# A change to a kernel

A Trainium2 kernel in Tile. Each change is traced through the code before it is run; then its result is given, and at the end why.

## The inputs

From the reference program:

~~~python
kernel_name = 'mk_gps_d1_gnn_r8_0d0820'
~~~

The reference program's inputs, by name, type and shape:

~~~text
x: float32 [1250, 512]
src: int32 [40000]
dst: int32 [40000]
L0_gnn_W1: float32 [512, 1024]
L0_gnn_b1: float32 [1024]
L0_gnn_W2: float32 [1024, 512]
L0_gnn_b2: float32 [512]
L0_gnn_eps: float32 [1]
L0_mix_W_qkv: float32 [1536, 512]
L0_mix_W_out: float32 [512, 512]
L0_mix_b_out: float32 [512]
L0_ffn_router_w: float32 [16, 512]
L0_ffn_router_b: float32 [16]
L0_ffn_w1: float32 [16, 256, 512]
L0_ffn_b1: float32 [16, 256]
L0_ffn_w2: float32 [16, 512, 256]
L0_ffn_b2: float32 [16, 512]
~~~

## The kernel

This version passes the check below. Parts that the changes do not touch are left out, as marked.

~~~python
from contextlib import ExitStack
import concourse.bass as bass
import concourse.tile as tile
from concourse import mybir
from concourse._compat import with_exitstack
F32 = mybir.dt.float32
F32R = mybir.dt.float32r
F16 = mybir.dt.float16
I32 = mybir.dt.int32
U32 = mybir.dt.uint32
AF = mybir.ActivationFunctionType
ALU = mybir.AluOpType
AX = mybir.AxisListType
PSUM = bass.MemoryType.PSUM
DRAM = bass.MemoryType.DRAM
N = 1250
D = 512
HID = 1024
H, DH = 8, 64
E, FF = 16, 256
NE = 40000
LN_EPS = 1e-5
P = 128
NT = (N + P - 1) // P
ROWS = [min(P, N - t * P) for t in range(NT)]
DC = D // P
HC = HID // P
FC = FF // P
HP = H // 2
GROUPS = [(0, 4), (4, 3), (7, 3)]
CHUNKS = [(t * P, sum(ROWS[t:t + n])) for t, n in GROUPS]
WMAX = max(w for _, w in CHUNKS)
PROJ = [(0, 2), (2, 2), (4, 3), (7, 3)]
GIN = [(7, 3), (0, 3), (3, 4)]
ROUTES = [(7, 3), (0, 3), (3, 2), (5, 2)]
GW = 4 * P
XR = 5
BT = 2
EARLY = 4
SQ = (8, 3)
SQUARES = 64
SCALE_AT = 20
WO = 12
VIA = (12, 13)
NCK = (NE + P - 1) // P
TAIL = NE - (NCK - 1) * P
BANK = 51
def window(c):
    part = (c + 0.5) / NCK
    half = 3 + 19 * (part * (1 - part)) ** 0.5
    lo = max(round(c * P * N / NE - half), 0)
    end = min(int((c * P + P - 1) * N / NE + half) + 1, N)
    split_at = GIN[0][0] * P
    for k in list(range(0, split_at, BANK)) + list(range(split_at, N, BANK)):
        if lo + 1 == k:
            lo = k
        elif k == end - 1:
            end = k
    return lo, end - lo
LO, WIDE = zip(*[window(c) for c in range(NCK)])
WIN = max(WIDE)
AG = 4
SLOTS = 27
MAXSLOTS = E + (2 * N - E) // P
PLACES = E * NT
DUMMY = N
XS = 2048.0
@with_exitstack
def gps_layer(ctx: ExitStack, tc: tile.TileContext, x, edges, spans, eye, g_w1, g_b1, g_w2, g_b2, g_eps,
              w_qkv, w_out, b_out, router_w, router_b, e_w1, e_b1, e_w2, e_b2, out):
    nc = tc.nc
    def f32(ap):
        return ap.bitcast(F32)
    def everywhere(ap, n):
        return bass.AP(tensor=ap.tensor, offset=ap.offset, ap=[[0, n], [1, ap.shape[-1]]])
    const = ctx.enter_context(tc.tile_pool(name="const", bufs=1))
    small = ctx.enter_context(tc.tile_pool(name="small", bufs=4))
    dram = ctx.enter_context(tc.tile_pool(name="dram", bufs=1, space=DRAM))
    d_base = dram.tile([2, P, DC, N], F32, name="d_base")
    d_xr = dram.tile([NT * P, D], F32, name="d_xr")
    d_q = dram.tile([2, D, N], F32, name="d_q")
    d_k = dram.tile([2, D, N], F32, name="d_k")
    d_w = dram.tile([2, E, P, 2, DC * FF], F16, name="d_w")
    d_y = dram.tile([N + P, D + E], F32, name="d_y")
    ident = const.tile([P, P], F32, name="ident")
    ln_eps = const.tile([P, 1], F32, name="ln_eps")
    nc.vector.memset(ln_eps, LN_EPS)
    b1 = const.tile([P, HC], F32, name="b1")
    eps1 = const.tile([P, 1], F32, name="eps1")
    flag = const.tile([1, 1], I32, name="flag")
    k_exp = const.tile([P, 1], I32, name="k_exp")
    v_exp = const.tile([P, 1], I32, name="v_exp")
    o_exp = const.tile([P, 1], I32, name="o_exp")
    esquares = const.tile([P, 4, E], F32, name="esquares")
    e_exp = esquares[:, :3].bitcast(I32)
    def layernorm(dst, src, r):
        stats = small.tile([P, nc.vector.BN_STATS_DIM], F32, name="stats")
        nc.vector.bn_stats(stats[:r], src[:r])
        mv = small.tile([P, nc.vector.BN_AGGR_DIM], F32, name="mv")
        nc.vector.bn_aggr(mv[:r], stats[:r])
        rstd = small.tile([P, 1], F32, name="rstd")
        nc.scalar.activation(rstd[:r], mv[:r, 1:2], AF.Sqrt, bias=ln_eps[:r])
        nc.vector.reciprocal(rstd[:r], rstd[:r])
        nc.vector.tensor_scalar(dst[:r], src[:r], mv[:r, 0:1], rstd[:r], op0=ALU.subtract, op1=ALU.mult)
    def transposed(pt, src, r, pe=nc.tensor):
        for c in range(DC):
            pe.transpose(pt[:, c, :r], src[:r, c * P:(c + 1) * P], ident[:r, :r])
    def split(hi, lo, src, sub):
        nc.scalar.copy(hi, src)
        sub.tensor_tensor(lo, src, f32(hi), ALU.subtract)
    def three(ps, terms, pe=nc.tensor, begin=True, end=True):
        n = len(terms)
        for i, ((ah, al), (bh, bl)) in enumerate(terms):
            pe.matmul(ps, ah, bh, start=(begin and i == 0), stop=False)
            pe.matmul(ps, al, bh, start=False, stop=False)
            pe.matmul(ps, ah, bl, start=False, stop=(end and i == n - 1))
    ps1 = ExitStack()
    mmp = ps1.enter_context(tc.tile_pool(name="mmp", bufs=4, space=PSUM))
    avp = ps1.enter_context(tc.tile_pool(name="avp", bufs=2, space=PSUM))
    cntp = ps1.enter_context(tc.tile_pool(name="cntp", bufs=2, space=PSUM))
    def counting():
        split_at = GIN[0][0] * P
        for start, stop in ((split_at, N), (0, split_at)):
            own = [c for c in range(NCK) if LO[c] < stop and LO[c] + WIDE[c] > start]
            parts = []
            for c in own:
                d, end = max(LO[c], start), min(LO[c] + WIDE[c], stop)
                parts.append([])
                while d < end:
                    k = start + (d - start) // BANK * BANK
                    n = min(end, k + BANK) - d
                    parts[-1].append((k, d, n))
                    d += n
            final = {k: c for c, ps in zip(own, parts) for k, d, n in ps}
            banks = {}
            for i, c in enumerate(own):
                if i % AG == 0:
                    n = min(AG, len(own) - i)
                    a4 = ep.tile([P, P, AG], F16, name="a4", bufs=3)
                    nc.vector.tensor_tensor(a4[:, :, :n], io_lo[:, :, :n],
                                            low[:, None, c:c + n].to_broadcast([P, P, n]), ALU.is_equal)
                b = ep.tile([P, NT, WIN], F16, name="b", bufs=7)
                turn = next(onehots)
                turn.tensor_scalar(b[:, :, :WIDE[c]], io_win[:, :, :WIDE[c]], win[:, c:c + 1], None,
                                        op0=ALU.is_equal)
                for k, d, n in parts[i]:
                    new = k not in banks
                    if new:
                        banks[k] = cntp.tile([P, NT, BANK], F32, name="cnt")
                    nc.tensor.matmul(banks[k][:, :, d - k:d - k + n], a4[:, :, i % AG],
                                     b[:, :, d - LO[c]:d - LO[c] + n], start=new, stop=(c == final[k]),
                                     skip_group_check=True)
                    if c == final[k]:
                        w = min(BANK, stop - k)
                        nc.scalar.copy(cts[start][:, :, k - start:k - start + w], banks.pop(k)[:, :, :w])
                yield
    def share(of, on):
        k = 0
        while True:
            k += of
            yield nc.gpsimd if k >= on else nc.vector
            k %= on
    counter = counting()
    onehots = share(0, 1)
    def count(n):
        for _ in range(n):
            next(counter, None)
    keep = ExitStack()
    ctp = keep.enter_context(tc.tile_pool(name="ctp", bufs=1))
    cts = {0: ctp.tile([P, NT, GIN[0][0] * P], F16, name="ct0")}
    x16 = ctp.tile([P, 2, NT, D], F16, name="x16")
    first = ExitStack()
    xop = ExitStack()
    ep = xop.enter_context(tc.tile_pool(name="edges", bufs=1, side="right"))
    cts[GIN[0][0] * P] = ep.tile([P, NT, N - GIN[0][0] * P], F16, name="ct1")
    low = ep.tile([P, NCK], F16, name="low")
    win = ep.tile([P, NCK], F32, name="win")
    io_lo = ep.tile([P, P, AG], F16, name="io_lo")
    io_win = ep.tile([P, NT, WIN], F16, name="io_win")
    wk = first.enter_context(tc.tile_pool(name="wk", bufs=6))
    xo = xop.enter_context(tc.tile_pool(name="xo", bufs=1, side="right"))
    hpool = xop.enter_context(tc.tile_pool(name="heads", bufs=2, side="right"))
    xT = xo.tile([P, 2, DC, N], F32R, name="xT", tag="xo")
    wq = hpool.tile([P, 2, DC, D], F32R, name="wq", tag="head")
    wk_ = hpool.tile([P, 2, DC, D], F32R, name="wk_", tag="head")
    lna = ExitStack()
    lw = lna.enter_context(tc.tile_pool(name="lnw", bufs=2))
    xts = {}
    xns = {}
    stats = {}
    flat = {}
    wts = []
    ALLBUT = {mybir.EngineType.PE, mybir.EngineType.Activation, mybir.EngineType.DVE, mybir.EngineType.Pool,
              mybir.EngineType.SP}
    def load_x(t):
        r = ROWS[t]
        xts[t] = lw.tile([P, D], F32, name="xt", bufs=NT)
        nc.sync.dma_start(xts[t][:r], x[t * P:t * P + r, :])
    def load_w(c0, c):
        st = lw.tile([P, D], F32, name="wst", bufs=4) if c0 < 2 * D else lw.tile([P, D], F32, name="xt", bufs=NT)
        nc.sync.dma_start(st, w_qkv[c * P:(c + 1) * P, c0:c0 + D])
        wts.append(st)
    def weights(w, c, sub, first=False):
        nc.scalar.copy(w[:, 0, c, :], wts[0])
        lo = sub.tensor_tensor(w[:, 1, c, :], wts[0], f32(w[:, 0, c, :]), ALU.subtract)
        if first:
            tc.keep_in_program_order(lo)
        wts.pop(0)
    def square(w, which):
        for c in range(DC):
            junk = lw.tile([P, D], F16, name="junk", bufs=1)
            nc.scalar.activation(junk, f32(w[:, 0, c, :]), AF.Square, accum_out=squares[:, which, c:c + 1])
    def pin(t, ins):
        if t < 2:
            tc.keep_in_program_order(ins)
    def norm_a(t):
        r = ROWS[t]
        sums = small.tile([P, nc.vector.BN_STATS_DIM], F32, name="stats")
        pin(t, nc.vector.bn_stats(sums[:r], xts[t][:r]))
        mv = small.tile([P, nc.vector.BN_AGGR_DIM], F32, name="mv")
        pin(t, nc.vector.bn_aggr(mv[:r], sums[:r]))
        rstd = small.tile([P, 1], F32, name="rstd")
        nc.scalar.activation(rstd[:r], mv[:r, 1:2], AF.Sqrt, bias=ln_eps[:r])
        stats[t] = (mv, rstd)
    def norm_b(t):
        r = ROWS[t]
        mv, rstd = stats.pop(t)
        xns[t] = lw.tile([P, D], F32, name="xn", bufs=7)
        pin(t, nc.vector.reciprocal(rstd[:r], rstd[:r]))
        pin(t, nc.vector.tensor_scalar(xns[t][:r], xts[t][:r], mv[:r, 0:1], rstd[:r], op0=ALU.subtract, op1=ALU.mult))
    def norm_c(t):
        r = ROWS[t]
        flat[t] = mmp.tile([P, DC, P], F32, name="mm")
        transposed(flat[t], xns[t], r)
        nc.scalar.copy(xT[:, 0, :, t * P:t * P + r], flat[t][:, :, :r])
    def norm_d(t):
        r = ROWS[t]
        cols = slice(t * P, t * P + r)
        pt = flat[t]
        pin(t, nc.vector.tensor_tensor(xT[:, 1, :, cols], pt[:, :, :r], f32(xT[:, 0, :, cols]), ALU.subtract))
    def norm_f(t):
        r = ROWS[t]
        cols = slice(t * P, t * P + r)
        pt = flat.pop(t)
        bt = lw.tile([P, DC, P], F32, name="bt")
        nc.scalar.activation(bt[:, :, :r], pt[:, :, :r], AF.Copy, scale=eps1)
        nc.sync.dma_start(d_base[0, :, :, cols], bt[:, :, :r])
    def norm_e(t):
        r = ROWS[t]
        xr = lw.tile([P, D], F32, name="xr")
        nc.gpsimd.tensor_add(xr[:r], xts[t][:r], xns[t][:r])
        nc.gpsimd.tensor_add(xr[:r], xr[:r], bias[:r])
        nc.sync.dma_start(d_xr[t * P:t * P + r, :], xr[:r])
        tc.keep_in_program_order(nc.scalar.activation(x16[:r, 0, t, :], xns[t][:r], AF.Copy, scale=XS))
        nc.vector.scalar_tensor_tensor(x16[:r, 1, t, :], xns.pop(t)[:r], XS, x16[:r, 0, t, :], op0=ALU.mult,
                                       op1=ALU.subtract)
    def load_chunk(n, pool, queue=nc.sync, **kw):
        w, e, i = n // (2 * E), n // 2 % E, n % 2
        st = pool.tile([P, D], F32, name="wst", **kw)
        queue.dma_start(st, (e_w1, e_w2)[w][e].rearrange("p a b -> p (a b)")[:, i * D:(i + 1) * D])
        return e, w, i, st
    def expert_squares(ns, pool, ahead, **kw):
        loaded = [load_chunk(n, pool, **kw) for n in ns[:ahead]]
        for n in list(ns[ahead:]) + [None] * len(loaded):
            if n is not None:
                loaded.append(load_chunk(n, pool, **kw))
            e, w, i, st = loaded.pop(0)
            nc.scalar.activation(st, st, AF.Square, accum_out=esquares[:, 2 * w + i, e:e + 1])
            yield
    with tc.tile_pool(name="prep", bufs=1) as pp:
        ei = pp.tile([P, 2, NCK], I32, name="ei")
        lw_ = pp.tile([P, 2, NCK], F16, name="lw_")
        off = pp.tile([P, NCK], F32, name="off")
        t1 = pp.tile([P, NCK], I32, name="t1")
        t2 = pp.tile([P, NCK], F32, name="t2")
        bias = lw.tile([P, D], F32, name="bias", bufs=1)
        squares = pp.tile([P, 3, DC], F32, name="squares")
        ones32 = pp.tile([P, P], F32, name="ones32")
        bias2 = lw.tile([P, D], F32, name="bias2", tag="xr")
        order = ExitStack()
        if True:
# ... lines 282 to 296 left out
            far = pp.tile([P, 1], F32, name="far")
# ... lines 298 to 303 left out
            pf = avp.tile([1, P], F32, name="pf", tag="pav")
# ... lines 305 to 318 left out
        def edge_values():
            nc.vector.tensor_scalar(t1, ei[:, 0, :], P - 1, None, op0=ALU.bitwise_and)
            nc.vector.tensor_copy(low, t1)
            nc.vector.memset(low[TAIL:, NCK - 1:], -1.0)
            nc.vector.tensor_scalar(t1, ei[:, 0, :], 7, None, op0=ALU.arith_shift_right)
            nc.vector.tensor_copy(t2, t1)
            nc.vector.scalar_tensor_tensor(win, t2, float(WIN), win, op0=ALU.mult, op1=ALU.add)
            nc.vector.scalar_tensor_tensor(win, off, -1e4, win, op0=ALU.mult, op1=ALU.add)
        def exponents(i, n):
            ps = avp.tile([P, n * DC], F32, name="pf", tag="pav")
            nc.tensor.matmul(ps, ones32, squares[:, i:i + n, :].rearrange("p a b -> p (a b)"), start=True, stop=True)
            total = small.tile([P, n], F32, name="total")
            nc.vector.tensor_reduce(total, ps.rearrange("p (a b) -> p a b", a=n), AX.X, ALU.add)
            e = small.tile([P, n], I32, name="exps")
            nc.vector.tensor_scalar(e, total.bitcast(I32), 23, None, op0=ALU.arith_shift_right)
            return e
        def power(dst, e, top, most):
            nc.vector.tensor_scalar(e, e, 1, None, op0=ALU.add)
            nc.vector.tensor_scalar(e, e, 1, None, op0=ALU.arith_shift_right)
            nc.vector.tensor_scalar(e, e, -1, top, op0=ALU.mult, op1=ALU.add)
            nc.vector.tensor_scalar(e, e, most, None, op0=ALU.min)
            nc.vector.tensor_scalar(dst, e, 23, None, op0=ALU.arith_shift_left)
        def key_scale():
            e = exponents(0, 2)
            both = small.tile([P, 1], I32, name="both")
            nc.vector.tensor_tensor(both, e[:, 0:1], e[:, 1:2], ALU.add)
            power(k_exp, both, 273, 250)
            nc.vector.tensor_scalar(o_exp, both, -1, 381, op0=ALU.mult, op1=ALU.add)
        def value_scale():
            e = exponents(2, 1)
            power(v_exp, e, 200, 200)
            nc.vector.tensor_tensor(o_exp, o_exp, e, ALU.subtract)
            nc.vector.tensor_scalar(o_exp, o_exp, 1, 254, op0=ALU.max, op1=ALU.min)
            nc.vector.tensor_scalar(o_exp, o_exp, 23, None, op0=ALU.arith_shift_left)
        def project(w, pr, ci):
            a, n = PROJ[ci][0] * P, sum(ROWS[PROJ[ci][0]:sum(PROJ[ci])])
            ps = mmp.tile([P, WMAX], F32, name="mm")
            m = slice(pr * P, (pr + 1) * P)
            three(ps[:, :n], [((w[:, 0, c, m], w[:, 1, c, m]), (xT[:, 0, c, a:a + n], xT[:, 1, c, a:a + n]))
                              for c in range(DC)])
            return ps
        def projected(ps, dst, scale, pr, ci):
            a, n = PROJ[ci][0] * P, sum(ROWS[PROJ[ci][0]:sum(PROJ[ci])])
            hi = wk.tile([P, WMAX], F32R, name="qhi", tag="wk")
            lo = wk.tile([P, WMAX], F32R, name="qlo", tag="wk")
            nc.scalar.activation(hi[:, :n], ps[:, :n], AF.Copy, scale=scale)
            nc.vector.scalar_tensor_tensor(lo[:, :n], ps[:, :n], scale, f32(hi[:, :n]), op0=ALU.mult, op1=ALU.subtract)
            for i, t in ((0, hi), (1, lo)):
                nc.sync.dma_start(dst[i, pr * P:(pr + 1) * P, a:a + n], f32(t[:, :n]))
# ... lines 368 to 373 left out
        if True:
# ... lines 375 to 387 left out
            for ci in range(len(PROJ)):
                for w, dst, scale in ((wq, d_q, DH ** -0.5), (wk_, d_k, f32(k_exp))):
                    for pr in range(HP):
                        if u == 28:
                            wv = hpool.tile([P, 2, DC, D], F32R, name="wv", tag="head")
# ... lines 393 to 421 left out
                        if u == 6:
                            squaring = expert_squares(range(SQUARES), lw, 3, bufs=4, queue=nc.sync)
                        if u >= 6:
                            squared += 2.4
# ... lines 426 to 436 left out
    vp = att.enter_context(tc.tile_pool(name="vp", bufs=1, reuse_waits="tile"))
    v = vp.tile([P, NT, H, 2 * DH], F32R, name="v")
    v16 = vp.tile([P, NT, H, DH], F16, name="v16")
    rp = att.enter_context(tc.tile_pool(name="rp", bufs=6, reuse_waits="tile"))
    for t in range(NT):
        r = ROWS[t]
        cols = slice(t * P, t * P + r)
        ps = mmp.tile([P, D], F32, name="mm")
# ... lines 445 to 452 left out
    oT = xo.tile([P, 2, HP, N], F32R, name="oT", tag="xo")
    def load_head(h):
        t = hpool.tile([P, 3, N], F32R, name="qk", tag="head")
        rows = slice(h * DH, (h + 1) * DH)
        for i in range(2):
            nc.sync.dma_start(f32(t[i * DH:(i + 1) * DH, 0, :]), d_q[i, rows, :])
            for s in range(2):
                nc.sync.dma_start(f32(t[s * DH:(s + 1) * DH, 1 + i, :]), d_k[i, rows, :])
        return t
    def expert_scales():
        ones32 = wk.tile([P, P], F32, name="ones32", tag="wk")
        nc.gpsimd.memset(ones32, 1.0)
        work = wk.tile([P, 8 + FC, E], F32, name="work", tag="wk")
# ... lines 466 to 470 left out
        ps = mmp.tile([P, 5, E], F32, name="psq", tag="mm")
# ... lines 472 to 487 left out
    onehots = share(0, 1)
    squaring = expert_squares(range(SQUARES, 4 * E), wk, 2, tag="wk")
    units = [(h, ci, m) for h in range(H) for ci in range(len(CHUNKS)) for m in range(NT)]
    heads = {0: load_head(0), 1: load_head(1)}
# ... lines 492 to 494 left out
    def scores(u):
# ... lines 496 to 501 left out
        ps = mmp.tile([P, WMAX], F32, name="mm")
        for i in range(2):
            nc.tensor.matmul(ps[:r, :w], qk[:, 1 + i, m * P:m * P + r], qk[:, 0, a:a + w], start=(i == 0), stop=(i == 1))
        hi = rp.tile([P, WMAX], F32R, name="rhi")
        lo = rp.tile([P, WMAX], F16, name="rlo")
# ... lines 507 to 509 left out
    def attend(u):
# ... lines 511 to 513 left out
        if m == 0:
            pav[u[:2]] = avp.tile([P, WMAX], F32, name="pav")
# ... lines 516 to 523 left out
        if m == NT - 1:
            del pav[u[:2]]
            pr, s = h // 2, h % 2
            if (pr, ci) not in op:
                op[pr, ci] = wk.tile([P, WMAX], F32, name="op", tag="wk")
            o = op[pr, ci]
            tmp = wk.tile([DH, WMAX], F32, name="tmp", tag="wk")
# ... lines 531 to 535 left out
    LOOK = 3
    for i in range(len(units) + LOOK):
# ... lines 538 to 542 left out
        if i % SQ[1] == 0 and i >= SQ[0]:
            next(squaring, None)
        if i == SCALE_AT:
            expert_scales()
    onehots = share(0, 1)
    wo = hpool.tile([P, 2, HP, D], F32R, name="wo", tag="head")
    for c in range(HP):
        st = wk.tile([P, D], F32, name="wst", tag="wk")
# ... lines 551 to 556 left out
    gp = g1.enter_context(tc.tile_pool(name="gp", bufs=1, reuse_waits="tile"))
    g0 = ExitStack()
    gw = g0.enter_context(tc.tile_pool(name="gw", bufs=4, reuse_waits="tile"))
    sw = g0.enter_context(tc.tile_pool(name="sw0", bufs=4, reuse_waits="tile"))
    w1 = gp.tile([P, 2, DC, HID], F32R, name="w1")
    def split_experts(ns, pool, ahead, ve=nc.vector, se=nc.scalar, st_=nc.sync, lag=False):
        loaded = [load_chunk(n, pool, bufs=5) for n in ns[:ahead]]
        for n in list(ns[ahead:]) + [None] * ahead:
# ... lines 565 to 567 left out
            parts = pool.tile([P, 2, D], F16, name="parts", bufs=4)
# ... lines 569 to 590 left out
    def split_some(n):
        for _ in range(n):
            next(splitting, None)
    def gin_weights(gw, w, src):
        st = gw.tile([P, D], F32, name="wst", bufs=5)
        nc.sync.dma_start(st, src)
        split(w[:, 0], w[:, 1], st, nc.vector)
    def span(ci):
        t, n = GIN[ci]
        return t * P, sum(ROWS[t:t + n])
    rT = {}
    hT = {}
    def counts_of(ci):
        a, w = span(ci)
        start = a if ci == 0 else 0
        return cts[start][:, :, a - start:a - start + w]
    def neigh(ci, c, pool, pe=nc.tensor):
        a, w = span(ci)
        ps = pool()
        for s in range(NT):
            for i in range(2):
                pe.matmul(ps[:, :w], x16[:, i, s, c * P:(c + 1) * P], counts_of(ci)[:, s, :],
                          start=(s == 0 and i == 0), stop=(s == NT - 1 and i == 1))
        return ps
    def load_own(ci, c):
        a, w = span(ci)
        bt = gw.tile([P, GW], F32, name="bt", bufs=BT)
        nc.sync.dma_start(bt[:, :w], d_base[bass.ds(stray, 1), :, c, a:a + w].rearrange("a p n -> (a p) n"))
        return bt
    stray = nc.values_load(flag[0:1, 0:1], engines=(mybir.EngineType.SP,), min_val=0, max_val=1,
                           skip_runtime_bounds_check_because="a comparison's outcome")
    rT[0] = gp.tile([P, 2, DC, GW], F32R, name="rT")
    for c in range(DC):
        bt = load_own(0, c)
        w = span(0)[1]
        ps = neigh(0, c, lambda: mmp.tile([P, GW], F32, name="mm"))
        r = gw.tile([P, GW], F32, name="r", tag="gw")
# ... lines 628 to 631 left out
    for t in range(NT):
        r = ROWS[t]
        cols = slice(t * P, t * P + r)
        xr = gw.tile([P, D], F32, name="xr", tag="gw")
        nc.sync.dma_start(xr[:r], d_xr[t * P:t * P + r, :])
        ps = mmp.tile([P, D], F32, name="mm")
# ... lines 638 to 650 left out
    rt = ctx.enter_context(tc.tile_pool(name="rt", bufs=1, side="right", reuse_waits="tile"))
    gw = g2.enter_context(tc.tile_pool(name="gw2", bufs=4, side="right", reuse_waits="tile"))
    g3 = ExitStack()
    g4 = ExitStack()
    sw = g3.enter_context(tc.tile_pool(name="sw", bufs=4, side="right", reuse_waits="tile"))
    hp2 = g3.enter_context(tc.tile_pool(name="hp2", bufs=1, side="right", reuse_waits="tile"))
    nps = g4.enter_context(tc.tile_pool(name="nps", bufs=2, space=PSUM, reuse_waits="tile"))
    tps = g4.enter_context(tc.tile_pool(name="tps", bufs=1, space=PSUM, reuse_waits="tile"))
    lps = g4.enter_context(tc.tile_pool(name="lps", bufs=2, space=PSUM, reuse_waits="tile"))
    tab = g4.enter_context(tc.tile_pool(name="tab", bufs=1, space=PSUM, reuse_waits="tile"))
    hps = g4.enter_context(tc.tile_pool(name="hps", bufs=2, space=PSUM, reuse_waits="tile"))
    w2 = hp2.tile([P, 2, HC, D], F32R, name="w2")
    def iota(shape, pattern, name, base=0, mult=0):
        t = rt.tile(shape, F32, name=name)
        nc.gpsimd.iota(t, pattern=pattern, base=base, channel_multiplier=mult, allow_small_or_imprecise_dtypes=True)
        return t
    rw = rt.tile([P, DC, E], F32, name="rw")
    nc.gpsimd.dma_start(rw, router_w.rearrange("(c p) e -> p c e", p=P))
    valid = rt.tile([P, 1], F32, name="valid")
    colid16 = rt.tile([P, PLACES], F16, name="colid16")
    before = rt.tile([P, P], F16, name="before")
    until = rt.tile([E, E], F16, name="until")
    ones = rt.tile([P, P], F16, name="ones")
    upto = rt.tile([P, E], F16, name="upto0")
    u_exp = rt.tile([P, 2, E], I32, name="u_exp")
    e = rt.tile([P, 3, E], I32, name="e")
    rsum = rt.tile([P, E], F32, name="rsum")
    norms = rt.tile([P, NT, 2], F32, name="norms")
    nc.gpsimd.memset(norms, 0.0)
    rb = rt.tile([P, E], F32, name="rb")
    nc.gpsimd.dma_start(rb, everywhere(router_b, P))
    eb1 = rt.tile([P, E, FC], F32, name="eb1")
    nc.gpsimd.dma_start(eb1, e_b1)
    zero = gw.tile([P, D], F32, name="zero", tag="gw")
# ... lines 685 to 693 left out
    spare = rt.tile([1, P], F16, name="spare")
    nc.gpsimd.iota(spare, pattern=[[1, P]], base=DUMMY, channel_multiplier=0, allow_small_or_imprecise_dtypes=True)
    eb2 = rt.tile([4 * E, D], F32R, name="eb2")
    st = gw.tile([4 * E, D], F32, name="eb2_", tag="gw")
    nc.gpsimd.dma_start(st, bass.AP(tensor=e_b2.tensor, offset=e_b2.offset, ap=[[0, 4], [D, E], [1, D]]))
    ptab = tab.tile([P, PLACES], F32, name="ptab")
    class InOrder:
        def __init__(self, engine):
            self.engine = engine
        def __getattr__(self, name):
            def call(*args, **kwargs):
                return tc.keep_in_program_order(getattr(self.engine, name)(*args, **kwargs))
            return call
    ve, se, te, sy = InOrder(nc.vector), InOrder(nc.scalar), InOrder(nc.tensor), nc.sync
    def set_up():
# ... lines 709 to 723 left out
        ones32 = gw.tile([P, P], F32, name="ones32_", tag="gw")
        nc.gpsimd.memset(ones32, 1.0)
        psum = lps.tile([P, E], F32, name="psum", tag="pl")
# ... lines 727 to 744 left out
    def walk(gens):
        for gen in list(gens):
            if next(gen, True):
                gens.remove(gen)
    def group(fill, then=None):
        nonlocal some
        walk(steps_of)
        some += fill
        while some >= 1:
            next(splitting, None)
            some -= 1
        walk(steps_of)
        if biases and next(biases[0], True):
            biases.pop(0)
        if then:
            steps_of.append(then)
    def convolved(ci, c, ps, bt):
        w = span(ci)[1]
        r = gw.tile([P, GW], F32, name="r", tag="gw")
        ve.scalar_tensor_tensor(r[:, :w], ps[:, :w], 1.0 / XS, bt[:, :w], op0=ALU.mult, op1=ALU.add)
        se.copy(rT[ci][:, 0, c, :w], r[:, :w])
        yield False
        ve.tensor_tensor(rT[ci][:, 1, c, :w], r[:, :w], f32(rT[ci][:, 0, c, :w]), ALU.subtract)
        yield True
    def hid(ci, f, ps):
        w = span(ci)[1]
        h = gw.tile([P, GW], F32, name="h", tag="gw")
        se.activation(h[:, :w], ps[:, :w], AF.Relu, bias=b1[:, f:f + 1])
        se.copy(hT[ci][:, 0, f, :w], h[:, :w])
        yield False
        ve.tensor_tensor(hT[ci][:, 1, f, :w], h[:, :w], f32(hT[ci][:, 0, f, :w]), ALU.subtract)
        yield True
    def load_w2(f):
        st = sw.tile([P, D], F32, name="wst", bufs=5)
        sy.dma_start(st, g_w2[f * P:(f + 1) * P, :])
        return st
    def split_w2(f, st):
        se.copy(w2[:, 0, f, :], st)
        yield False
        ve.tensor_tensor(w2[:, 1, f, :], st, f32(w2[:, 0, f, :]), ALU.subtract)
        yield True
    def hidden(ci, fill):
        w = span(ci)[1]
        hT[ci] = hp2.tile([P, 2, HC, GW], F32R, name="hT")
        r = rT.pop(ci)
        for f in range(HC):
            ps = hps.tile([P, GW], F32, name="ph")
# ... lines 792 to 802 left out
    def neighbours(ci, fill):
        rT[ci] = gp.tile([P, 2, DC, GW], F32R, name="rT")
        loaded = [load_own(ci, 0)]
        for c in range(DC):
            if c + 1 < DC:
                loaded.append(load_own(ci, c + 1))
            ps = neigh(ci, c, lambda: nps.tile([P, GW], F32, name="pn"), te)
            spare_bank[0] = hps
            if loaded_w2:
                steps_of.append(split_w2(*loaded_w2.pop(0)))
            group(fill, convolved(ci, c, ps, loaded.pop(0)))
    spare_bank = [None]
    loaded_w2 = []
    def load_xr(t):
        r = ROWS[t]
        xrs[t] = gw.tile([P, D], F32, name="xr2", bufs=XR)
        if r < P:
            nc.gpsimd.memset(xrs[t], 0.0)
        sy.dma_start(xrs[t][:r], d_xr[t * P:t * P + r, :])
    bulk = []
    def tokens(ci, t, fill):
# ... lines 824 to 826 left out
        ps = nps.tile([P, D], F32, name="pn")
# ... lines 828 to 836 left out
    def normed(t, ps):
# ... lines 838 to 843 left out
        stats = small.tile([P, nc.vector.BN_STATS_DIM], F32, name="stats")
        ve.bn_stats(stats[:r], xr[:r])
        mv = small.tile([P, nc.vector.BN_AGGR_DIM], F32, name="mv")
# ... lines 847 to 856 left out
        pt = tps.tile([P, DC, P], F32, name="pt")
        transposed(pt, xr, P, te)
        yield False
        yT = gw.tile([P, DC, P], F32, name="yT", tag="gw")
# ... lines 861 to 867 left out
        if t == t0:
            lgs[ri] = (lps.tile([P, 3, E], F32, name="pl"), rt.tile([P, 3, E], F32, name="lg", bufs=2),
                       rt.tile([P, 3, 8], F32, name="top", bufs=2), rt.tile([P, 3, 8], U32, name="at", bufs=2))
# ... lines 871 to 877 left out
        y = gw.tile([P, D], F32, name="y", tag="gw")
# ... lines 879 to 887 left out
    def route(ri):
# ... lines 889 to 892 left out
        who = rt.tile([P, 3, 2], F32, name="who", bufs=2)
        ve.tensor_copy(who[:, :n], at[:, :n, :2])
        pick = rt.tile([P, 3, 2, E], F32, name="pick", bufs=2)
# ... lines 896 to 901 left out
        both = rt.tile([P, 3, E], F16, name="both", bufs=2)
        ve.tensor_tensor(both[:, :n], pick[:, :n, 0, :], pick[:, :n, 1, :], ALU.add)
        low = rt.tile([P, 3], F32, name="low_", bufs=2)
        ve.tensor_scalar(low[:, :n], top[:, :n, 0], -1.0, None, op0=ALU.mult)
        yield False
        total = rt.tile([P, 3], F32, name="total", bufs=2)
# ... lines 908 to 910 left out
        pr = lps.tile([P, 3, E], F32, name="pl")
        for t in range(n):
            te.matmul(pr[:, t, :], before, both[:, t, :], start=True, stop=False)
            te.matmul(pr[:, t, :], ones, upto, start=False, stop=True)
            more = rt.tile([P, E], F16, name="upto", bufs=3)
# ... lines 916 to 919 left out
        mine = rt.tile([P, 3, 2, E], F32, name="mine", bufs=2)
        ve.tensor_tensor(mine[:, :n], pick[:, :n], pr[:, :n, None, :].to_broadcast([P, n, 2, E]), ALU.mult)
        rank = rt.tile([P, 6], F32, name="rank", bufs=2)
        ve.tensor_reduce(rank[:, :k], mine[:, :n].rearrange("p t k e -> p (t k) e"), AX.X, ALU.add)
        ge = rt.tile([P, 6, NT - 1], F32, name="ge", bufs=2)
        ve.tensor_tensor(ge[:, :k], rank[:, :k, None].to_broadcast([P, k, NT - 1]),
                         steps[:, None, :].to_broadcast([P, k, NT - 1]), ALU.is_ge)
        block = rt.tile([P, 6], F32, name="block", bufs=2)
        ve.tensor_reduce(block[:, :k], ge[:, :k], AX.X, ALU.add)
        col = rt.tile([P, 6], F32, name="col", bufs=2)
# ... lines 930 to 932 left out
        diff = rt.tile([P, 3, 2], F32, name="diff", bufs=2)
# ... lines 934 to 937 left out
        def gates():
            ve.reciprocal(total[:, :n], total[:, :n])
            full = rt.tile([P, 3, 2, E], F32, name="full", bufs=3)
# ... lines 941 to 955 left out
        place = rt.tile([P, 6, P], F16, name="place")
        made = []
        for j in range(k):
            ve.tensor_scalar(place[:, j, :], colid16[:, :P], rank[:, j:j + 1], None, op0=ALU.is_equal)
            told = rt.tile([P, PLACES], F16, name="told", bufs=4)
# ... lines 961 to 973 left out
    def bias2(t, twice):
        nonlocal turning
        r = ROWS[t]
        parts = rt.tile([P, 4, E], F32R, name="parts", bufs=3)
# ... lines 978 to 983 left out
        pg = (mps or tps).tile([4 * E, P], F32, name="pg", tag="mht" if mps else "pt")
        te.transpose(pg, f32(parts).rearrange("p a e -> p (a e)"), ident)
        yield False
        gT = rt.tile([4 * E, P], F32R, name="gT", bufs=2)
# ... lines 988 to 990 left out
        pb = pool.tile([P, D], F32, name="pb", tag=("my", "mh")[t % 2] if mps else "pn" if pool is nps else "ph")
# ... lines 992 to 997 left out
    for ci in range(len(GIN)):
# ... lines 999 to 1005 left out
        for t in range(GIN[ci][0], sum(GIN[ci])):
            if ci == 2 and t == 3:
                g1.close()
                keep.close()
                mp = ctx.enter_context(tc.tile_pool(name="mp", bufs=1, reuse_waits="tile"))
                ew1 = mp.tile([P, E, 2, DC * FF], F16, name="ew1")
# ... lines 1012 to 1023 left out
    mp2 = ctx.enter_context(tc.tile_pool(name="mp2", bufs=1, reuse_waits="tile"))
    ews = (ew1, mp2.tile([P, E, 2, DC * FF], F16, name="ew2"))
# ... lines 1026 to 1031 left out
    pc = lps.tile([E, 1], F32, name="pc", tag="pl")
    nc.tensor.matmul(pc, upto, ones[:, :1], start=True, stop=True)
    more = rt.tile([E, NT - 1], F32, name="more")
    nc.vector.tensor_scalar(more, steps[:E], pc, None, op0=ALU.is_lt)
    blocks = rt.tile([E, 1], F16, name="blocks")
    nblocks = rt.tile([E, 1], F32, name="nblocks")
    nc.vector.tensor_reduce(nblocks, more, AX.X, ALU.add)
    nc.vector.tensor_scalar_add(blocks, nblocks, 1.0)
    skip = rt.tile([E, 1], F16, name="skip")
    nc.vector.tensor_scalar(skip, nblocks, -1.0, float(NT - 1), op0=ALU.mult, op1=ALU.add)
    pe = lps.tile([E, 1], F32, name="pe", tag="pl")
    nc.tensor.matmul(pe, until, blocks, start=True, stop=True)
    done = rt.tile([E, MAXSLOTS], F16, name="done")
    nc.vector.tensor_scalar(done, colid[:E, :MAXSLOTS], pe, None, op0=ALU.is_ge)
    pw = lps.tile([1, 2 * MAXSLOTS + 1], F32, name="pw", tag="pl")
# ... lines 1047 to 1049 left out
    whoi = rt.tile([1, 2 * MAXSLOTS + 1], I32, name="whoi")
    nc.vector.tensor_scalar(whoi[:, :MAXSLOTS], pw[:, :MAXSLOTS], float(E - 1), None, op0=ALU.min)
    blk = rt.tile([1, MAXSLOTS], F32, name="blk")
# ... lines 1053 to 1055 left out
    node = rt.tile([P, PLACES + 1], U32, name="node")
    known = nc.vector.tensor_copy(node[:, :PLACES], ptab)
    nc.vector.tensor_copy(node[:, PLACES:], dummy)
    mw = ctx.enter_context(tc.tile_pool(name="mw", bufs=2, reuse_waits="tile"))
# ... lines 1060 to 1062 left out
    def slots(ids, begun=None):
# ... lines 1064 to 1066 left out
        def fetch(s):
            k = min(s, E - 1)
            e = 0
            if s:
# ... lines 1071 to 1077 left out
                at = mw.tile([P, 1], U32, name="at", bufs=8)
# ... lines 1079 to 1082 left out
            g = mw.tile([P, D + E], F32, name="g", bufs=6)
# ... lines 1084 to 1089 left out
        def turn(s):
            g, e, k = st[s]
            pt = mps.tile([P, DC, P], F32, name="mt")
            transposed(pt, g, P)
            gT = mw.tile([P, 2, DC, P], F16, name="gT")
            nc.scalar.activation(gT[:, 0], pt, AF.Copy, scale=XS)
            nc.vector.scalar_tensor_tensor(gT[:, 1], pt, XS, gT[:, 0], op0=ALU.mult, op1=ALU.subtract)
            st[s] = (gT, e, k)
        def matrix(e, k, w, part, c, n):
            return ews[w][:, :k][:, bass.ds(e, 1), part, c * n:(c + 1) * n].rearrange("p a n -> p (a n)")
        def product(ps, a, e, k, w, chunks, n):
            for c in range(chunks):
                for i, j in ((0, 0), (0, 1), (1, 0)):
                    nc.tensor.matmul(ps, a[:, i, c, :], matrix(e, k, w, j, c, n), start=(c + i + j == 0),
                                     stop=(c == chunks - 1 and i == 1))
        def up(s):
            gT, e, k = st[s]
            ph = mps.tile([P, 2, FF], F32, name="mh")
# ... lines 1108 to 1113 left out
            h = mw.tile([P, FF], F32, name="mhid")
# ... lines 1115 to 1117 left out
        def act(s):
            h, e, k = st[s]
            pt = mps.tile([P, FC, P], F32, name="mht")
            for f in range(FC):
                nc.tensor.transpose(pt[:, f, :], h[:, f * P:(f + 1) * P], ident)
            hT = mw.tile([P, FC, P], F32, name="mhT")
# ... lines 1124 to 1127 left out
            parts = mw.tile([P, 2, FC, P], F16, name="mparts")
# ... lines 1129 to 1132 left out
        def down(s):
            hT, e, k = st.pop(s)
            py = mps.tile([P, D], F32, name="my")
            product(py, hT, e, k, 1, FC, D)
            y = mw.tile([P, D], F32, name="my_", bufs=3)
            at, g = where.pop(s)
            nc.scalar.activation(y, py, AF.Copy, scale=g[:, D:D + k][:, bass.ds(e, 1)])
            nc.gpsimd.indirect_dma_start(out[:, :], bass.IndirectOffsetOnAxis(ap=at, axis=0), y, None,
                                         compute_op=ALU.add)
# ... lines 1142 to 1158 left out
    def begun():
# ... lines 1160 to 1165 left out
        mps = ctx.enter_context(tc.tile_pool(name="mps", bufs=2, space=PSUM, reuse_waits="tile"))
# ... lines 1167 to 1177 left out
def stray_edges(tc, x, ei, off, eps, ident, layernorm, transposed, d_base, dram, pp):
    nc = tc.nc
    with tc.tile_pool(name="sp", bufs=1) as sp:
        d_add = dram.tile([N + P, D], F32, name="d_add")
        zero = sp.tile([P, D], F32, name="szero", tag="sown")
# ... lines 1183 to 1186 left out
        own_eps = sp.tile([P, 1], F32, name="seps")
        nc.sync.dma_start(own_eps, eps)
        pid = sp.tile([P, 1], F32, name="spid")
        nc.gpsimd.iota(pid, pattern=[[0, 1]], base=0, channel_multiplier=1, allow_small_or_imprecise_dtypes=True)
        col = sp.tile([P, P], F32, name="scol", tag="swide")
        nc.gpsimd.iota(col, pattern=[[1, P]], base=0, channel_multiplier=0, allow_small_or_imprecise_dtypes=True)
        earlier = sp.tile([P, P], F32, name="searlier")
        nc.vector.tensor_scalar(earlier, col, pid, None, op0=ALU.is_lt)
        spare = sp.tile([P, 1], F32, name="sspare")
        nc.vector.tensor_scalar_add(spare, pid, float(DUMMY))
        with tc.For_i(0, NCK, 1) as i:
            src = sp.tile([P, 1], U32, name="ssrc")
            nc.vector.tensor_copy(src, ei[:, 0, bass.ds(i, 1)])
            dst = sp.tile([P, 1], F32, name="sdst")
            nc.vector.tensor_copy(dst, ei[:, 1, bass.ds(i, 1)])
            on = sp.tile([P, 1], F32, name="son")
            nc.vector.tensor_copy(on, off[:, bass.ds(i, 1)])
            rows = sp.tile([P, D], F32, name="srows", tag="srows")
            nc.gpsimd.indirect_dma_start(rows, None, x, bass.IndirectOffsetOnAxis(ap=src, axis=0))
            xn = sp.tile([P, D], F32, name="sxn", tag="sown")
            layernorm(xn, rows, P)
            nc.vector.tensor_scalar(xn, xn, on, None, op0=ALU.mult)
            wide = sp.tile([P, P], F32, name="swide", tag="swide")
            nc.vector.tensor_copy(wide, dst.to_broadcast([P, P]))
            pd = pp.tile([P, P], F32, name="mm")
            nc.tensor.transpose(pd, wide, ident)
            same = sp.tile([P, P], F32, name="ssame")
            nc.vector.tensor_scalar(same, pd, dst, None, op0=ALU.is_equal)
            pa = pp.tile([P, D], F32, name="mm")
            nc.tensor.matmul(pa, same, xn, start=True, stop=True)
            add = sp.tile([P, D], F32, name="sadd", tag="srows")
            nc.vector.tensor_copy(add, pa)
            nc.vector.tensor_tensor(same, same, earlier, ALU.mult)
            seen = sp.tile([P, 1], F32, name="sseen")
            nc.vector.tensor_reduce(seen, same, AX.X, ALU.max)
            at = sp.tile([P, 1], F32, name="sat")
            nc.vector.tensor_tensor(at, spare, dst, ALU.subtract)
            nc.vector.scalar_tensor_tensor(at, at, seen, dst, op0=ALU.mult, op1=ALU.add)
            to = sp.tile([P, 1], U32, name="sto")
# ... lines 1226 to 1228 left out
        for t in range(NT):
            r = ROWS[t]
            cols = slice(t * P, t * P + r)
            rows = sp.tile([P, D], F32, name="srows", tag="srows")
            nc.sync.dma_start(rows[:r], d_add[cols, :])
            own = sp.tile([P, D], F32, name="sown", tag="sown")
# ... lines 1235 to 1238 left out
            pt = pp.tile([P, DC, P], F32, name="mm")
            transposed(pt, rows, r)
            bt = sp.tile([P, DC, P], F32, name="sbt", tag="sown")
            nc.vector.tensor_copy(bt[:, :, :r], pt[:, :, :r])
            nc.sync.dma_start(d_base[1, :, :, cols], bt[:, :, :r])
def kernel(**inputs):
# ... lines 1245 to 1275 left out
    for name, v in laid.items():
        v = _np.ascontiguousarray(v)
        arrays[f"in_{name}"] = v
        args.append(nc.dram_tensor(f"in_{name}", v.shape, mybir.dt.from_np(v.dtype), kind="ExternalInput").ap())
    args.append(nc.dram_tensor("out_0", (N + P, D), F32, kind="ExternalOutput").ap())
# ... lines 1281 to 1285 left out
~~~

## The check

Each version is built for the chip and then run in the instruction-level simulator with its race detector on. The run must end, and the outputs must be finite and agree with the reference within bounds. A version can fail by a data race, a semaphore race, a deadlock, NaN or inf, wrong values, a read of memory that it has not written, or a refusal by the build. The simulator fills memory that was never written with NaN and refuses most reads of bytes that still belong to an earlier tile. Tile gives a tile its slot at its first write; tiles of one tag take their slots in the order in which the code first writes them, while other ready work may be reordered; a deadlock over slots is found when the kernel is built.

## Change 1, to the kernel above

~~~diff
--- before.py
+++ after.py
@@ -38,8 +38,8 @@
 BT = 2
 EARLY = 4
 SQ = (8, 3)
-SQUARES = 64
-SCALE_AT = 20
+SQUARES = 0
+SCALE_AT = 225
 WO = 12
 VIA = (12, 13)
 NCK = (NE + P - 1) // P
~~~

### Trace

1. Hunk 1 (only hunk). `SQUARES` goes 64 -> 0: it sets the range drawn in the projection phase (pool `lw`, tag `wst`) and in the attention phase (pool `wk`, tag `wk`). `SCALE_AT` goes 20 -> 225: the attention iteration at which `expert_scales()` is emitted, using `wk` tiles `ones32` and `work` and PSUM tag `mm`. `esquares` is the buffer between them.

2. Is the first generator legal when empty? `expert_squares(range(0), lw, 3, ...)` makes `loaded = []`, and the loop runs over `[] + [None] * 0`. It ends at its first `next` with nothing loaded. The printed call on the later `squaring` gives `next` a default; the consumer in the projection loop is left out. It passed with a generator that could be exhausted, and nothing printed needs a yielded value. `lw`'s `wst` tag still has its writer in `load_w`, so no tile is left unwritten.

3. How many chunks must the second generator do? `range(0, 4 * E)` is 64. With `ahead` 2, the first `next` loads 0, 1 and 2, squares 0, then yields. There are 62 trips with a load and 2 with `None`, so 64 yields and one activation per `next`.

4. When do those happen? `units` holds 8 * 3 * 10 = 240 entries, so `i` runs 0..242. The guard is `i % SQ[1] == 0 and i >= SQ[0]`: first at i=9 (chunk 0), then 12 (chunk 1). A middle trip at i=105 does chunk 32. Chunk 63 comes at 9 + 63*3 = 198. Calls up to 240 find it exhausted and return `None`.

5. Does `expert_scales()` see every column? Chunk n writes `esquares[:, 2 * w + i, e:e + 1]` with w=n//32, e=n//2%16, i=n%2. Chunk 0 gives (0,0), chunk 33 gives (3,0), chunk 63 gives (3,15). All 4*16 columns are written by i=198, and the call is emitted at i=225. 225 is below 243, so the call does occur. The read-after-write is traced by Tile through the tile, so the ScalarE accumulator result is ordered before its reader.

6. Could a later square overwrite the exponents aliased by `e_exp = esquares[:, :3].bitcast(I32)`? No square is emitted after 198, so nothing follows the scaling at 225. Consumers of the scales in `split_experts` come after the attention loop in the printed order. The body of `expert_scales` is partly left out and no claim is made about it.

7. Slots of tag `wk`, 6 in number. Do held tiles exhaust them? Per head pair, `op[pr, ci]` is created in the even head for ci=0,1,2 and kept until the odd head: 3 live. Two chunks remain in `loaded` between calls. At an attend finish, `tmp` makes 3+2+1 = 6. At a `next`, `tmp` has had its uses in program order, and the appended load makes 3+3 = 6. Exactly six, never seven from printed tiles. Example: i=33, units up to 30, which is h=1 ci=0: 3 ops with a tmp just used, then chunk 8 is squared and 10 loaded.

8. Would rotation rather than a free slot break this? The passing code already holds the first op through more than six `wk` allocations (its own, `ones32` and `work` at i=20, tmp and op of the next two chunks, then tmp of the odd head), so slots come from whichever is free. The remaining lines of `attend` are left out; any unseen `wk` tile there would matter.

9. At i=225 the unit attended is 222: h=7, ci=1, m=2. Op (3,0) ended at unit 219, so 2 ops are live. No squares remain loaded; `ones32` and `work` bring the total to 4. The PSUM tile `psq` takes one of four `mm` slots beside scores, as one extra tile between iterations, the same demand as at i=20.

10. Sizes and operands: `st` is [P, 512] F32 = 2048 bytes, equal to the `op` tile's WMAX=512 columns, so the slot does not grow. `load_chunk(n, pool, tag="wk")` uses the default `queue=nc.sync`. `activation(st, st, AF.Square, ...)` is an in-place SBUF operand on ScalarE. The Trainium skill's ScalarE page describes a miss in the active table set as prevented by compiler-placed loads, so mixing Square with attention's functions costs at most time.

11. Do head loads on SP stall behind chunk loads in a cycle? A chunk load waits for a `wk` slot released by work emitted earlier in program order, which needs only earlier head loads. No cycle follows.

12. Weighing: no fault is found. The riskiest new access is the `wk` chunk load beside three live ops, closed by `bufs=6` with `ahead` 2; next is the `esquares` read, closed by 198 < 225. The forecast is a pass, with residual doubt about the left-out lines.

Verdict before the run: it passes the check (chance of passing: 88 in 100).

### Result

The version passed the check.

## Why change 1 passed

A near version read memory that it had not written, or went out of bounds:

~~~text
RuntimeError: Attempt to read data for sbuf tensor esquares_78 (id: 14) accessed memory that's partially uninitialized
~~~

From that version to this one:

~~~diff
--- before.py
+++ after.py
@@ -40,5 +40,5 @@
 SQ = (8, 3)
 SQUARES = 0
-SCALE_AT = 20
+SCALE_AT = 225
 WO = 12
 VIA = (12, 13)
~~~

`expert_scales()` needs every column of `esquares`, and with `SQUARES = 0` none is written during projection. All 64 chunks now come from `squaring = expert_squares(range(SQUARES, 4 * E), wk, 2, tag="wk")`. The guard `if i % SQ[1] == 0 and i >= SQ[0]` pulls one chunk at i = 9, 12, 15 and so on. Chunk n is squared at 9 + 3n, so chunk 63 is done at i = 198. `if i == SCALE_AT` with 225 comes after that and inside `range(len(units) + LOOK)`, which ends at 242.

The near version kept `SCALE_AT = 20` with `SQUARES = 0`. By then only i = 9, 12, 15 and 18 had pulled, so 4 of the 64 `[P, 1]` columns were written. The message says `esquares_78` was read while "partially uninitialized". The reader is likely in `expert_scales`, whose body is mostly left out. The deciding rule is the check's ban on reading unwritten memory, shown by the message; the counts come from the code. Tile orders a read after the writes already traced, and cannot wait for writes the code emits later.

In the kernel before the change, `SQUARES = 64` made the attention range empty, and projection was to write all columns before i = 20. The moved scaling call is therefore what makes the moved squares safe.

The trace in hindsight. The forecast was right. Step 5, with the schedule in step 4, decided it: 64 columns written by i = 198, read at 225. The pass settles for this build the doubts of steps 7, 8 and 11 over the six `wk` slots and a cycle with head loads, and that of step 2 over the empty first generator. Step 2's "It passed with a generator that could be exhausted" rested on left-out lines. Steps 6, 7 and 9 also leaned on unseen parts of `split_experts`, `attend` and `expert_scales`. Chip behaviour was not run.

To carry over. When a change moves the writes of a shared buffer into a later paced loop, compute the iteration of the last write and check that the code emits the reader after it, and still within the loop.
